# A change to a kernel

A Trainium2 kernel in raw Bass. Each change is traced through the code before it is run; then its result is given, and at the end why.

## The inputs

From the reference program:

~~~python
kernel_name = 'mk_flamingo_gated_d4_seqx_r8_c6f1cf'
~~~

The reference program's inputs, by name, type and shape:

~~~text
x: float32 [4, 256, 128]
ctx_1024: float32 [4, 256, 128]
mask_BxSxS2_bk0: bool [4, 256, 256]
g_xattn: float32 [4]
g_ffn: float32 [4]
L0_xattn_Wq: float32 [128, 128]
L0_xattn_Wk: float32 [128, 128]
L0_xattn_Wv: float32 [128, 128]
L0_xattn_Wo: float32 [128, 128]
L0_ffn_W_Q: float32 [128, 128]
L0_ffn_W_K: float32 [128, 128]
L0_ffn_W_O: float32 [128, 128]
L0_ffn_W_inv: float32 [128, 128]
L0_ffn_V_fwd: float32 [8, 128, 64]
L0_ffn_W_fwd: float32 [8, 128, 64]
L0_ffn_U_fwd: float32 [8, 128, 64]
L0_ffn_b_fwd: float32 [8, 128]
L0_ffn_V_inv: float32 [8, 128, 64]
L0_ffn_W_inv_exp: float32 [8, 128, 64]
L0_ffn_U_inv: float32 [8, 128, 64]
L0_ffn_b_inv: float32 [8, 128]
L0_ffn_router_w1: float32 [128, 128]
L0_ffn_router_b1: float32 [128]
L0_ffn_router_w2: float32 [8, 128]
L0_ffn_router_b2: float32 [8]
L0_ffn_alpha_bi: float32 []
L0_ffn_expert_bias: float32 [8]
L1_xattn_Wq: float32 [1024, 128]
L1_xattn_Wkv: float32 [2048, 128]
L1_xattn_Wo: float32 [128, 1024]
L1_xattn_nbias: float32 [1]
L1_ffn_centroids: float32 [8, 128]
L1_ffn_gamma: float32 [8, 128]
L1_ffn_beta: float32 [8, 128]
L1_ffn_W1: float32 [8, 512, 128]
L1_ffn_b1: float32 [8, 512]
L1_ffn_W2: float32 [8, 128, 512]
L1_ffn_b2: float32 [8, 128]
L2_ffn_kernel: float32 [128, 128]
L2_ffn_bias: float32 [128]
L2_ffn_a: float32 [128, 16]
L2_ffn_b: float32 [16, 128]
L3_xattn_ln_l_w: float32 [128]
L3_xattn_ln_l_b: float32 [128]
L3_xattn_ln_c_w: float32 [128]
L3_xattn_ln_c_b: float32 [128]
L3_xattn_Wq: float32 [128, 1024]
L3_xattn_Wkv: float32 [128, 2048]
L3_xattn_Wo: float32 [1024, 128]
L3_xattn_bo: float32 [128]
L3_ffn_gate_w: float32 [8, 128]
L3_ffn_gate_k: float32 [8, 128, 512]
L3_ffn_up_k: float32 [8, 128, 512]
L3_ffn_down_k: float32 [8, 512, 128]
L3_ffn_sh_gate: float32 [128, 256]
L3_ffn_sh_up: float32 [128, 256]
L3_ffn_sh_down: float32 [256, 128]
~~~

## The kernel

This version passes the check below. Parts that the changes do not touch are left out, as marked.

~~~python
from contextlib import ExitStack
import numpy as np
import concourse.bass as bass
from concourse import mybir
F32 = mybir.dt.float32
F32R = mybir.dt.float32r
U8 = mybir.dt.uint8
ALU = mybir.AluOpType
ACT = mybir.ActivationFunctionType
AX = mybir.AxisListType
P = 128
B, S, D = 4, 256, 128
T = B * S
NT = T // P
H = 16
HALF = 512
E = 8
BLK = 32
GH = P // BLK
NG = H // GH
DH8 = D // H
DH = 64
NQ = 4
QW = 4 * DH
NKT = 4
# ... lines 26 to 30 left out
SMALL = {}
N_SMALL = 0
# ... lines 33 to 39 stand in the diff
):
# ... lines 41 to 45 left out
W_B = 4 * QW
W_F1 = 1024
W_F3 = 1536
W_SH = 768
NF = 4
class Order:
    def __init__(self, eng, sem):
        self.eng, self.sem = eng, sem
# ... lines 54 to 60 left out
    def done(self, ins):
        ins.then_inc(self.sem, 1)
        if self.i is None:
            self.base += 1
        else:
            self.local += 1
        return ins
    def wait(self):
        self.eng.wait_ge(self.sem, self.base if self.i is None else self.i * self.per + (self.base + self.local))
    def step(self, ins):
        self.done(ins)
        self.wait()
START = 4
class Signal:
    def __init__(self, sem, per, passes):
# ... lines 76 to 82 stand in the diff
            return stack.enter_context(nc.sbuf_tensor(name, shape, dt))
        def sem(name):
            return stack.enter_context(nc.semaphore(name))
        sm = sb("small_operands", [P, N_SMALL])
        res = sb("residual", [P, NT, D])
        xn = sb("normed_tokens", [P, NT, D])
        xf = sb("normed_t", [P, T])
        xh = sb("normed_t_high", [P, T], F32R)
        xl = sb("normed_t_low", [P, T], F32R)
        out_t = sb("sublayer_out_t", [P, T])
        ctok = sb("context_tokens", [P, NT, D])
        ch = sb("context_t_high", [P, T], F32R)
        cl = sb("context_t_low", [P, T], F32R)
        gate = sb("tanh_gates", [P, 8])
# ... lines 97 to 106 left out
        Z = (Sums(""), Sums("_context"))
        raw_a = sb("raw_a", [P, E * W_F1])
        raw_b = sb("raw_b", [P, E * W_F3 + W_SH])
        RA0, RF0 = 0, NG * W_A
        RB3 = 0
        RB1, CAP = 0, NQ * W_B + 1024
# ... lines 113 to 117 left out
        def col(name, a=0, n=None):
            at, width = SMALL[name]
            return sm[:, at + a:at + (width if n is None else a + n)]
        ident = col("ident")
        ps = stack.enter_context(nc.psum_tensor("banks", [P, 8, HALF], F32))
        def bank(i, n=1):
            return ps[:, i, :] if n == 1 else ps[:, i:i + n, :].rearrange("p a b -> p (a b)")
        def half(t, h):
            return t[:, h * HALF:(h + 1) * HALF]
# ... lines 127 to 134 left out
        s_cv, s_cp, s_cr, s_cn, s_ct, s_cf, s_cl = [sem("context_" + n) for n in (
            "variance_ready", "power_ready", "factors_ready", "tile_ready", "half_transposed", "half_copied", "half_split")]
        s_gate = sem("gates_ready")
        s_ctx = sem("context_split")
        s_ve = sem("ln_variance_ready")
        s_pow = sem("ln_power_ready")
        s_xn = sem("ln_tile_ready")
        s_xt = sem("ln_half_transposed")
        s_xf = sem("ln_half_copied")
        s_xs = sem("ln_half_split")
        s_rt = sem("out_half_back")
# ... lines 146 to 155 left out
        def norm_stats(order, t0, z, src):
# ... lines 157 to 161 left out
            order.wait()
        def norm_sums(dve, order, n, h, src):
# ... lines 164 to 166 left out
            if n == 6:
                ins = nc.vector.tensor_scalar(z.ve[:, at], z.mv[:, at, 1], 1.0 + EPS, EPS * EPS, ALU.mult, ALU.add)
# ... lines 169 to 175 stand in the diff
            dve.wait_ge(s_pow, 2 * n + h + 1)
            order.step(nc.vector.tensor_tensor(rt[:, :], z.rs[:, at], z.rs[:, at], ALU.mult))
            order.step(nc.vector.scalar_tensor_tensor(out=rt[:, :], in0=rt[:, :], scalar=-0.5, in1=z.ve[:, at],
# ... lines 179 to 184 stand in the diff
        def norm_dve_tokens(dve, order, n, src, dst, meanwhile=None, tail=None, first=0, early=None):
            for h in range(first, 2):
                if tail is not None:
                    tail(h)
                norm_sums(dve, order, n, h, src)
            if early is not None:
                early()
            for h in range(2):
                norm_tiles(dve, order, n, h, src, dst)
            if meanwhile is not None:
                meanwhile()
# ... lines 196 to 198 left out
        def norm_half_pool(pool, n, h):
            z = Z[0]
            at = slice(4 * h, 4 * h + 4)
            pool.wait_ge(s_ve, 2 * n + h + 1)
            nc.gpsimd.tensor_tensor(z.rs[:, at], z.ve[:, at], mhalf[:, :], ALU.pow).then_inc(s_pow, 1)
        def stream(n, k=1):
            for _ in range(n):
# ... lines 206 to 212 stand in the diff
                    pe.wait_ge(s_ve, 2 * n + h + 1)
                    stream(6)
            for h in range(2):
# ... lines 216 to 222 stand in the diff
            for h in range(2):
                norm_half_act(act, m, h, f32, high, w, b, k)
        def norm_half_act(act, m, h, f32=True, high=None, w=None, b=None, k=4):
            act.wait_ge(s_xt, 2 * m + h + 1)
            act.wait_ge(s_xs, 2 * splits(m))
            if f32 and w is None:
                ins = nc.scalar.activation(half(xf, h), bank(k + h), ACT.Copy)
            elif f32:
                ins = nc.scalar.activation(half(xf, h), bank(k + h), ACT.Identity, bias=b, scale=w)
            if high is not None:
                ins = nc.scalar.activation(half(high, h), bank(k + h), ACT.Copy)
            ins.then_inc(s_xf, 1)
        def norm_dve_split(dve, order, m, hi, lo, from_bank=True, k=6):
            for h in range(2):
                norm_half_split(dve, order, m, h, hi, lo, from_bank, k)
        def norm_half_split(dve, order, m, h, hi, lo, from_bank=True, k=4):
# ... lines 239 to 250 left out
        def tokens_half(src, w, h):
            for t in range(4):
                last = nc.tensor.matmul(ps[:, 6 + h, t * P:(t + 1) * P],
                                        src[:, (4 * h + t) * P:(4 * h + t + 1) * P], w, start=True, stop=True)
            last.then_inc(s_rt, 1)
# ... lines 256 to 259 left out
        def back_half(dve, order, r, n, h, signal=None):
            dve.wait_ge(s_rt, 2 * r + h + 1)
            t = res[:, 4 * h:4 * h + 4, :].rearrange("p t d -> p (t d)")
            ins = nc.vector.scalar_tensor_tensor(out=t, in0=bank(6 + h), scalar=gate[:, n:n + 1], in1=t,
                                                 op0=ALU.mult, op1=ALU.add)
            if signal is None:
                order.step(ins)
            else:
                ins.then_inc(signal, 1)
        A = signals("a", NG, yp=4, y=4, v=2, mx=16, red=16, m2=2, mt=2, yf=2, s=8, p=8, pv=4,
                    raw=2, rt=2, att=2)
# ... lines 271 to 286 left out
        a_att = wf[:, 7168:8192].rearrange("p (t d) -> p t d", t=NT)
# ... lines 288 to 317 left out
        def small_pe(pe, c, m):
            def at(name, k):
                pe.wait_ge(A[name].sem, A[name].at(c, 0, k))
            def stream(n, k=5, at=0):
                for _ in range(n):
                    nc.tensor.matmul(ps[:, k, at:at + P], ident, ident, start=True, stop=True)
# ... lines 324 to 420 left out
            def last_slot():
# ... lines 422 to 429 left out
                for k in range(2, 4):
                    scores_ready(x, k)
# ... lines 432 to 440 stand in the diff
                    pe.wait_ge(s_qw, 1)
# ... lines 442 to 448 left out
            def fill(n):
                if c == 0 and n < NT:
# ... lines 451 to 456 stand in the diff
            for n in range(8):
                maxima(0, n)
                if n < 2:
                    rows(1, n)
# ... lines 461 to 465 left out
                fill(n)
# ... lines 467 to 472 stand in the diff
        def small_selectors(copy, k):
            return copy(a_sel[:, 1024 * k:1024 * (k + 1)], raw_b[:, RSEL[k]:RSEL[k] + 1024])
        def small_operands_act(act):
            act.wait_ge(ld["ctx_t"], 16)
            nc.scalar.activation(half(ch, 0), half(out_t, 0), ACT.Copy).then_inc(s_ch, 1)
            act.wait_ge(ld["a0"], 16)
            nc.scalar.activation(a_w[0], raw_a[:, RA0:RA0 + 2 * P], ACT.Copy).then_inc(s_aw, 1)
# ... lines 480 to 486 left out
        def small_act(act, c):
            vsrc = a_vall if c == 0 else ctok[:, :, :].rearrange("p t d -> p (t d)")
            vsrc = vsrc.rearrange("p (t d) -> p t d", t=NT)
            def at(name, k):
                act.wait_ge(A[name].sem, A[name].at(c, 0, k))
# ... lines 492 to 510 left out
                nc.scalar.activation(half(a_raw, x % 2), bank(4), ACT.Copy).then_inc(A["raw"].sem, 1)
# ... lines 512 to 529 left out
                    value_tiles(x + 1)
# ... lines 531 to 536 stand in the diff
                act.wait_ge(s_va, 1)
            else:
                act.wait_ge(ld["ctx_tok"], 16)
            act.wait_ge(s_ainit, c + 1)
            for x in range(2):
                value_tiles(x)
# ... lines 543 to 548 stand in the diff
                act.wait_ge(s_ot, 2)
                small_out_copy(lambda dst, src: nc.scalar.activation(dst, src, ACT.Copy), 1)
# ... lines 551 to 564 left out
            def at(name, k):
                dve.wait_ge(A[name].sem, A[name].at(c, 0, k))
# ... lines 567 to 592 left out
                    .then_inc(A["att"].sem, 1)
# ... lines 594 to 615 left out
            pe.wait_ge(A["att"].sem, A["att"].at(0, NG, h - 1))
# ... lines 617 to 644 left out
        def context_tiles_act(act, h):
            act.wait_ge(s_cr, 1)
            for t in range(4 * h, 4 * h + 4):
                nc.scalar.activation(ctok[:, t, :], ctok[:, t, :], ACT.Identity, bias=Z[1].ve[:, t:t + 1],
                                     scale=Z[1].rs[:, t:t + 1]).then_inc(s_cn, 1)
        def context_pe(pe):
            for h in range(2):
                for t in range(4 * h, 4 * h + 4):
# ... lines 653 to 664 stand in the diff
        class Count:
            def __init__(self, name, total):
                self.sem, self.total = sem("w_" + name), total
            def wait(self, eng, c, n):
                if n > 0:
                    eng.wait_ge(self.sem, c * self.total + n)
        NG8 = 8 * NQ
# ... lines 672 to 678 stand in the diff
        w_v = wf[:, 0:2048].rearrange("p (t c) -> p t c", t=NT)
# ... lines 680 to 683 left out
        w_rows = nc.dram_tensor("reciprocal_rows", (2 * 8, S), F32, kind="Internal").ap()
# ... lines 685 to 690 stand in the diff
                last = mm3(ps[:, k, t * QW:(t + 1) * QW], (ch[:, tile], cl[:, tile]),
                           [v[:, 2 * QW:3 * QW] for v in w_w[i % 2]])
            last.then_inc(W["vp"].sem, 1)
        def wide_first_values_pe(pe, c, h):
            W["w"].wait(pe, c, 2)
            if c:
                pe.wait_ge(s_cl, h + 1)
            for n in range(2 * h, 2 * h + 2):
                wide_values(0, n, n)
        def wide_first_tiles_act(act, c, h):
            for m in range(2 * h, 2 * h + 2):
                W["vp"].wait(act, c, m + 1)
                nc.scalar.activation(w_v[:, 2 * m:2 * m + 2, :].rearrange("p t c -> p (t c)"),
                                     bank(m), ACT.Copy).then_inc(W["va"].sem, 1)
        def wide_pe(pe, c, n, m, raw, r0):
            def at(name, n):
                W[name].wait(pe, c, n)
# ... lines 708 to 740 left out
                last.then_inc(W["pv"].sem, 1)
# ... lines 742 to 764 stand in the diff
                if i < LAST:
# ... lines 766 to 772 stand in the diff
                                                wo, start=p == 0 and t == 0, stop=p == 1 and t == 3)
                last.then_inc(W["o"].sem, 1)
            def pair(x):
                values(2 * x)
                values(2 * x + 1)
# ... lines 778 to 805 left out
            def last_body(i):
                x = 4 * i
                pair(x)
                next_scores(x)
# ... lines 810 to 840 stand in the diff
# ... lines 841 to 848 left out
            def at(name, n):
                W[name].wait(act, c, n)
# ... lines 851 to 901 left out
        def wide_pool(pool, c):
            def add(g):
                W["p"].wait(pool, c, g + 1)
                W["dn"].wait(pool, c, g // 2)
                v = w_p[g % 3].rearrange("p (h k q) -> p h k q", h=2, k=2)
                nc.gpsimd.tensor_tensor(w_ps[g % 2].rearrange("p (h q) -> p h q", h=2), v[:, :, 0, :],
                                        v[:, :, 1, :], ALU.add).then_inc(W["ps"].sem, 1)
            def normalise(i, k):
                W["rb"].wait(pool, c, 32 * (i + 1))
                W["pvc"].wait(pool, c, 4 * i + 4)
                v = w_pv[c][i % 2][k]
                r = w_rb[c].rearrange("p (b k q) -> p k b q", b=2, k=4)[:, k]
                nc.gpsimd.tensor_tensor(v.rearrange("p (b q) -> p b q", b=2), v.rearrange("p (b q) -> p b q", b=2), r,
                                        ALU.mult).then_inc(W["nm"].sem, 1)
            for g in range(NG8):
                add(g)
# ... lines 918 to 924 stand in the diff
                W["row"].wait(sp, c, 16 * (i + 1))
                W["nm"].wait(sp, c, 4 * i)
# ... lines 927 to 932 stand in the diff
            wide_weights_high(dve, c, i, raw, r0)
            wide_weights_low(dve, c, i, raw, r0)
        def wide_weights_high(dve, c, i, raw, r0):
            qkv = raw[:, i * W_B + r0:i * W_B + r0 + 3 * QW]
            W["qk"].wait(dve, c, 8 * (i - 1))
# ... lines 938 to 942 left out
        def wide_dve(dve, order, c, raw, r0, second, clear, between, spare):
            def at(name, n):
                W[name].wait(dve, c, n)
            def low(x):
                h = x % 2
                at("eh", 2 * x + 1)
                nc.vector.tensor_tensor(half(w_q[1], h), bank(6), half(w_q[0], h).bitcast(F32), ALU.subtract)\
                    .then_inc(W["el"].sem, 1)
                at("eh", 2 * x + 2)
                nc.vector.tensor_tensor(half(w_k[1], h), bank(7), half(w_k[0], h).bitcast(F32), ALU.subtract)\
                    .then_inc(W["el"].sem, 1)
            def bound(g):
# ... lines 955 to 958 left out
                if c == 0:
                    ins = nc.vector.scalar_tensor_tensor(
                        out=v, in0=s, scalar=w_floor, op0=ALU.max, op1=ALU.min,
                        in1=cap[:, g % 4, :, :].rearrange("p k q -> p (k q)").unsqueeze(1).to_broadcast((P, 2, HALF)))
                else:
# ... lines 964 to 984 stand in the diff
                r = xn[:, 4 * h:4 * h + 4, :].rearrange("p t d -> p (t d)")
                nc.vector.tensor_tensor(r, r, bank(6 + h), ALU.add).then_inc(W["acc"].sem, 1)
            def pair(x):
                bound(2 * x + 2)
                bound(2 * x + 3)
            def body(i):
                for k in range(4):
                    x = 4 * i + k
                    low(x + 2)
# ... lines 994 to 1000 stand in the diff
                if i:
                    add(i - 1, 0)
# ... lines 1003 to 1006 left out
                reciprocal(i)
            def last_body(i):
# ... lines 1009 to 1030 stand in the diff
            second()
# ... lines 1032 to 1037 stand in the diff
        def tokens_in(dve, order, n, src, halves=(0, 1)):
            for h in halves:
                r = res[:, 4 * h:4 * h + 4, :].rearrange("p t d -> p (t d)")
                s = src[:, 4 * h:4 * h + 4, :].rearrange("p t d -> p (t d)")
                order.done(nc.vector.scalar_tensor_tensor(out=r, in0=s, scalar=gate[:, n:n + 1], in1=r,
                                                          op0=ALU.mult, op1=ALU.add))
            order.wait()
# ... lines 1045 to 1053 left out
        def split_stack(order, w, at, last=False):
            hi, lo = stk[:, :, at:at + E], stk[:, :, at + E:at + 2 * E]
            order.step(nc.vector.tensor_copy(hi.bitcast(F32R), w))
            ins = nc.vector.tensor_tensor(lo.bitcast(F32R), w, hi, ALU.subtract)
# ... lines 1058 to 1080 left out
        def softmax_act(act, n, scale=1.0, src=lg, dst=ex):
            act.wait_ge(s_lx, n + 1)
            nc.scalar.activation(dst, src, ACT.Exp, scale=scale).then_inc(s_le, 1)
        def logits_pe(src, w, k, at=0, ready=None):
# ... lines 1085 to 1153 left out
            def at(i, name, k):
                pe.wait_ge(F[name].sem, F[name].at(0, i, k))
# ... lines 1156 to 1225 left out
            def at(i, name, k):
                dve.wait_ge(F[name].sem, F[name].at(0, i, k))
# ... lines 1228 to 1277 left out
        s_gb, s_gd = sem("f1_bias_product"), sem("f1_bias_shifted")
# ... lines 1279 to 1287 left out
        def passes(eng, body, stacked=None):
            if stacked is not None:
                body(0, False, stacked)
# ... lines 1291 to 1303 stand in the diff
            def up(i, n):
# ... lines 1305 to 1311 left out
                def at(name, k):
                    pe.wait_ge(G[name].sem, G[name].at(0, i, k))
# ... lines 1314 to 1320 left out
                    last.then_inc(G["dn"].sem, 1)
# ... lines 1322 to 1342 left out
                def at(name, k):
                    act.wait_ge(G[name].sem, G[name].at(0, i, k))
# ... lines 1345 to 1364 left out
                    pool.wait_ge(G["acc"].sem, G["acc"].at(0, i, n - 1))
                    nc.gpsimd.tensor_tensor(half(out_t, h), half(out_t, h), g_t[h], ALU.add).then_inc(G["acc"].sem, 1)
            passes(pool, body)
        def f1_piece(dve, i, s, k):
# ... lines 1369 to 1377 left out
            elif k == 2:
                dve.wait_ge(G["w"].sem, G["w"].at(0, i, 5 * s + 1))
                ins = nc.vector.scalar_tensor_tensor(out=lo[:, 0:512], in0=w1, scalar=gam,
                                                     in1=hi[:, 0:512].bitcast(F32), op0=ALU.mult, op1=ALU.subtract)
            elif k == 3:
                dve.wait_ge(G["w"].sem, G["w"].at(0, i, 5 * s + 2))
                ins = nc.vector.tensor_tensor(lo[:, 512:1024], w2, hi[:, 512:1024].bitcast(F32), ALU.subtract)
            else:
                nc.vector.tensor_copy(g_b1[s], expert("b1", NF))
# ... lines 1387 to 1391 left out
                f1_piece(dve, 0, 0, k)
# ... lines 1393 to 1399 stand in the diff
            pick_max(order, oh, lg, t1, mcol)
            nc.vector.tensor_copy(lg, mcol.unsqueeze(2).to_broadcast((P, NT, E))).then_inc(s_lx, 1)
# ... lines 1402 to 1408 left out
                def at(name, k):
                    dve.wait_ge(G[name].sem, G[name].at(0, i, k))
# ... lines 1411 to 1432 left out
                dve.wait_ge(G["dn"].sem, G["dn"].at(0, i, 4 * q + 4))
                dve.wait_ge(G["cc"].sem, G["cc"].at(0, i, s + 1))
                dve.wait_ge(G["acc"].sem, G["acc"].at(0, i, q - 1))
# ... lines 1436 to 1442 left out
        q_w = sb("quant_weights", [P, D])
        s_qm, s_qa, s_ql, s_qw = [sem("quant_" + n) for n in ("row_max", "all_max", "low_rank", "ready")]
        def quant_pool(pool):
            pool.wait_ge(s_qm, 1)
            nc.gpsimd.partition_all_reduce(q_s[1][:, :], q_s[0][:, :], P, bass.bass_isa.ReduceOp.max).then_inc(s_qa, 1)
# ... lines 1448 to 1462 stand in the diff
            dve.wait_ge(s_qa, 1)
            dve.wait_ge(s_ql, 1)
            scale, inv, w = q_s[2][:, :], q_s[3][:, :], q_w[:, :]
# ... lines 1466 to 1501 left out
                def at(name, k):
                    pe.wait_ge(K[name].sem, K[name].at(0, i, k))
# ... lines 1504 to 1510 left out
                        .then_inc(K["dn"].sem, 1)
# ... lines 1512 to 1534 left out
            def at(i, name, k):
                act.wait_ge(K[name].sem, K[name].at(0, i, k))
# ... lines 1537 to 1564 left out
                    pool.wait_ge(K["acc"].sem, K["acc"].at(0, i, n - 1))
                    nc.gpsimd.tensor_tensor(half(out_t, h), half(out_t, h), k_t[h], ALU.add).then_inc(K["acc"].sem, 1)
# ... lines 1567 to 1585 left out
        def f3_dve(dve, order):
# ... lines 1587 to 1598 left out
            def at(i, name, k):
                dve.wait_ge(K[name].sem, K[name].at(0, i, k))
            def low(i, n):
                at(i, "ah", n + 1)
                at(i, "dn", n - 1)
                nc.vector.tensor_tensor(k_a[n % 2][1], k_af[n % 2], k_a[n % 2][0].bitcast(F32), ALU.subtract)\
                    .then_inc(K["al"].sem, 1)
# ... lines 1606 to 1615 left out
            def next_weights(i, s, k, last_pass):
# ... lines 1617 to 1623 left out
                elif k < 2:
# ... lines 1625 to 1628 left out
                    else:
                        dve.wait_ge(s_kw, 1)
                        ins = nc.vector.tensor_tensor(lo, w, hi.bitcast(F32), ALU.subtract)
# ... lines 1632 to 1669 left out
        def _(sp):
# ... lines 1671 to 1677 left out
            sp.dma_start(raw_b[:, RSEL[0]:RSEL[0] + 1024], sel[:, 0:1024]).then_inc(ld["sel"], 16)
            sp.dma_start(raw_b[:, RSEL[1]:RSEL[1] + 1024], sel[:, 1024:2048]).then_inc(ld["sel"], 16)
# ... lines 1680 to 1682 left out
            load(raw_b[:, RB1:RB1 + NQ * W_B], wb1, "b1")
            load(ctok[:, :, :], ctx_tok, "ctx_tok")
# ... lines 1685 to 1697 stand in the diff
            sp.wait_ge(s_out, 32)
        @block.gpsimd
        def _(pool):
# ... lines 1701 to 1714 left out
            f1_pool(pool)
# ... lines 1716 to 1723 stand in the diff
            wide_pool(pool, 1)
# ... lines 1725 to 1728 left out
        def _(act):
# ... lines 1730 to 1745 left out
            act.wait_ge(G["dn"].sem, G["dn"].at(0, PASSES, 0))
            for k in range(2):
# ... lines 1748 to 1758 stand in the diff
        @block.vector
        def _(dve):
# ... lines 1761 to 1763 left out
            norm_dve_tokens(dve, order, 0, res, xn, None, lambda h: dve.wait_ge(ld[("x", "x1")[h]], 16))
            small_context_dve(dve)
            small_project_dve(dve)
            dve.wait_ge(s_gate, 1)
# ... lines 1768 to 1773 stand in the diff
                mask_floor(dve, order)
# ... lines 1775 to 1783 left out
            def wide_half(c, n, h):
                W["acc"].wait(dve, c, 2 * LAST + h + 1)
                tokens_in(dve, order, n, xn, (h,))
            def wide_first(c, n, k):
# ... lines 1788 to 1796 stand in the diff
            tokens_in(dve, order, 3, xn)
            norm_dve_tokens(dve, order, 4, res, xn, None, lambda h: back_half(dve, order, 2, 3, h))
            norm_dve_split(dve, order, 4, xh, xl, k=4)
            def second_weights():
# ... lines 1801 to 1822 stand in the diff
# ... lines 1823 to 1827 left out
        def _(pe):
# ... lines 1829 to 1839 left out
            norm_pe(pe, 3, 3)
# ... lines 1841 to 1854 stand in the diff
def tokens_first(a):
# ... lines 1856 to 1859 left out
        for low in range(2):
# ... lines 1861 to 1873 left out
    build(nc, out=out, **aps)
# ... lines 1875 to 1877 left out
def layout(v):
    f = np.float32
    sm = np.zeros((P, N_SMALL), f)
    def put(name, a, rows=slice(None)):
        at, width = SMALL[name]
# ... lines 1883 to 1895 stand in the diff
    put("gates", np.stack([v["g_xattn"], v["g_ffn"]], 1).reshape(1, 8))
# ... lines 1897 to 1926 left out
    wf0 = np.zeros((P, NKT, 2, W_F0), f)
# ... lines 1928 to 1944 left out
    wf1 = np.zeros((P, E, W_F1), f)
    wf1[:, :, :512] = v["L1_ffn_W1"].transpose(2, 0, 1)
    wf1[:, :, 512:] = v["L1_ffn_W2"].reshape(E, D, NF, P).transpose(3, 0, 2, 1).reshape(P, E, NF * D)
    wf3 = np.zeros((P, E * W_F3 + W_SH), f)
# ... lines 1949 to 1957 left out
    arrays = dict(
        x=tokens_first(v["x"]), ctx_tok=tokens_first(c), ctx_t=np.ascontiguousarray(c.reshape(T, D).T),
        mask=np.ascontiguousarray(v["mask_BxSxS2_bk0"].reshape(B, S, 2, P).transpose(3, 0, 2, 1)).reshape(P, 2 * T),
        small=sm,
        wa0=np.concatenate([v["L0_xattn_Wq"].T, v["L0_xattn_Wk"].T], 1),
        sel=selectors(),
        wf0=wf0.reshape(P, 2 * NKT * W_F0),
        wb1=wide(v["L1_xattn_Wq"].T, kv1[:w].T, kv1[w:].T, v["L1_xattn_Wo"].T),
# ... lines 1966 to 1970 stand in the diff
~~~

## The check

Each version is built for the chip and then run in the instruction-level simulator with its race detector on. The run must end, and the outputs must be finite and agree with the reference within bounds. A version can fail by a data race, a semaphore race, a deadlock, NaN or inf, wrong values, a read of memory that it has not written, or a refusal by the build. The simulator fills memory that was never written with NaN and refuses most reads of bytes that still belong to an earlier tile.

## Change 1, to the kernel above

~~~diff
--- before.py
+++ after.py
@@ -33,7 +33,7 @@
 for _name, _width in (
     ("ident", P), ("wv0", P), ("one_rows", 1), ("inv_n", 2 * NT),
     ("iota", E), ("gates", 8), ("nbias", 1), ("alpha", 1), ("rb2", E), ("ebias", E), ("rb1", 1),
-    ("spread", 2 * P), ("den_ones", 5 * BLK), ("gamma", E), ("beta", E), ("b1", 4 * E), ("b2", E),
+    ("den_ones", 4 * BLK), ("gamma", E), ("beta", E), ("b1", 4 * E), ("b2", E),
     ("quant_bias", P), ("ln_l_w", 1), ("ln_l_b", 1), ("ln_c_w", 1), ("ln_c_b", 1), ("bo", P),
     ("centroids", E), ("gate_w", E), ("router_w2", E), ("b_experts", P), ("W_Q", P), ("W_K", P), ("W_inv", P),
     ("router_w1", P), ("W_O", P), ("wo0", P), ("quant_w", P), ("lora_a", P), ("lora_b", P), ("sel_e", E * P),
@@ -76,7 +76,7 @@
         self.sem, self.per, self.passes = sem, per, passes
     def at(self, call, i, k):
         return i * self.per + (call * self.per * self.passes + k + START)
-def build(nc, x, ctx_tok, ctx_t, mask, small, wa0, wf0, wb1, wf1, sel, wb3, wf3, out):
+def build(nc, x, ctx_tok, ctx_t, mask, small, wa0, wf0, wb1, wf1, sel, wb3, wf3, spreads, out):
     stack = ExitStack()
     with stack:
         def sb(name, shape, dt=F32):
@@ -169,7 +169,7 @@
             else:
                 ins = nc.vector.tensor_scalar(z.ve[:, at], z.mv[:, at, 1], EPS, None, ALU.add)
             ins.then_inc(s_ve, 1)
-        def norm_tiles(dve, order, n, h, src, dst):
+        def norm_factors(dve, order, n, h):
             z = Z[0]
             at = slice(4 * h, 4 * h + 4)
             dve.wait_ge(s_ve, 2 * n + h + 1)
@@ -179,6 +179,9 @@
                                                       op0=ALU.mult, op1=ALU.mult))
             order.step(nc.vector.scalar_tensor_tensor(out=z.rs[:, at], in0=rt[:, :], scalar=1.5, in1=z.rs[:, at],
                                                       op0=ALU.add, op1=ALU.mult))
+        def norm_tiles(dve, order, n, h, src, dst):
+            norm_factors(dve, order, n, h)
+            z = Z[0]
             for t in range(4 * h, 4 * h + 4):
                 nc.vector.tensor_scalar(dst[:, t, :], src[:, t, :], z.mv[:, t, 0:1], z.rs[:, t:t + 1],
                                         ALU.subtract, ALU.mult).then_inc(s_xn, 1)
@@ -206,7 +209,8 @@
                 nc.tensor.matmul(ps[:, k, 0:P], ident, ident, start=True, stop=True)
         def norm_pe(pe, n, m, src=xn, k=6):
             if n == 3:
-                f1_shifts_pe(pe, range(4, 8))
+                f1_shifts_pe(pe, range(6, 8))
+                stream(14, 4)
             elif n in (4, 7):
                 stream(6)
                 for h in range(2):
@@ -216,7 +220,7 @@
                 norm_half_pe(pe, n, h, src, k)
         def norm_half_pe(pe, n, h, src=xn, k=4):
             for t in range(4 * h, 4 * h + 4):
-                pe.wait_ge(s_xn, NT * n + t + 1)
+                pe.wait_ge(s_xn, NT * (n - (n > 5)) + t + 1)
                 last = nc.tensor.transpose(ps[:, k + h, (t % 4) * P:(t % 4 + 1) * P], src[:, t, :], ident)
             last.then_inc(s_xt, 1)
         def norm_act(act, m, f32=True, high=None, w=None, b=None, k=6):
@@ -432,9 +436,13 @@
                     scores(x, k, 0, 1)
                 if c == 0:
                     small_out_transposes(pe, 0)
+                else:
+                    raw_half_pe(pe, 0)
                 values(x, 0)
                 if c == 0:
                     small_out_product(pe, 0)
+                else:
+                    quant_half_pe(pe, 0)
                 values(x, 1)
                 sums_back(x)
                 if c == 0:
@@ -451,6 +459,8 @@
                     value_product(n)
                 stream(2 if c or n >= NT else 1, 0)
             pe.wait_ge(s_sel, 2 * c + 2)
+            if c:
+                quant_centre_pe(pe)
             for k in range(2):
                 rows(0, k)
                 stream(3, 6)
@@ -467,6 +477,8 @@
             maxima(1, 0)
             maxima_back(0)
             stream(6, 3)
+            if c:
+                pe.wait_ge(s_qc, 1)
             for x in range(STEPS - 1):
                 slot(x)
             last_slot()
@@ -531,6 +543,8 @@
             for x in range(2):
                 stacked(x, 0)
                 stacked(x, 1)
+            if c:
+                quant_centre_act(act)
             if c == 0:
                 act.wait_ge(s_vp, 1)
                 nc.scalar.activation(a_vall, bank(4, 2), ACT.Copy).then_inc(s_va, 1)
@@ -543,6 +557,7 @@
             for x in range(STEPS):
                 slot(x)
             if c:
+                raw_half_act(act, 0)
                 context_tiles_act(act, 0)
             sums(STEPS - 1)
             if c == 0:
@@ -653,12 +668,11 @@
                     pe.wait_ge(s_cn, t + 1)
                     last = nc.tensor.transpose(ps[:, 2 * h, (t % 4) * P:(t % 4 + 1) * P], ctok[:, t, :], ident)
                 last.then_inc(s_ct, 1)
-        def context_act(act):
-            for h in range(2):
-                act.wait_ge(s_ct, h + 1)
-                w, b = col("ln_c_w"), col("ln_c_b")
-                nc.scalar.activation(half(out_t, h), bank(2 * h), ACT.Identity, bias=b, scale=w)
-                nc.scalar.activation(half(ch, h), bank(2 * h), ACT.Identity, bias=b, scale=w).then_inc(s_cf, 1)
+        def context_act(act, h):
+            act.wait_ge(s_ct, h + 1)
+            w, b = col("ln_c_w"), col("ln_c_b")
+            nc.scalar.activation(half(out_t, h), bank(2 * h), ACT.Identity, bias=b, scale=w)
+            nc.scalar.activation(half(ch, h), bank(2 * h), ACT.Identity, bias=b, scale=w).then_inc(s_cf, 1)
         def context_low(pool, h):
             pool.wait_ge(s_cf, h + 1)
             nc.gpsimd.tensor_tensor(half(cl, h), half(out_t, h), half(ch, h).bitcast(F32), ALU.subtract).then_inc(s_cl, 1)
@@ -672,7 +686,7 @@
         LAST = NQ - 1
         W = {n: Count(n, t) for n, t in dict(
             w=2 * NQ, qk=NG8, eh=NG8, el=NG8, vp=4 * NQ, va=4 * NQ, s=NG8, y=NG8, p=NG8, ps=NG8, pv=NG8, pvc=4 * NQ,
-            dn=4 * NQ, rec=LAST + 4, row=16 * LAST, rb=32 * LAST, sp=4, nm=4 * LAST, at=4, o=2 * NQ, acc=2 * NQ).items()}
+            dn=4 * NQ, rec=NQ, row=16 * LAST, rb=32 * LAST, sp=4, nm=4 * LAST, at=4, o=2 * NQ, acc=2 * NQ).items()}
         w_q = (wr[:, 0:1024], wr[:, 1024:2048])
         w_k = (wr[:, 2048:3072], wr[:, 3072:4096])
         w_w = [(wr[:, a:a + 768], wr[:, a + 768:a + 1536]) for a in (7680, 4096)]
@@ -685,6 +699,8 @@
         w_pv = [[[t[:, a + 512 * k:a + 512 * (k + 1)] for k in range(4)] for t, a in ((wf, 6144), (s, 2048))]
                 for s in w_side]
         w_rec, w_den = xf[:, 0:S], xf[:, S:2 * S]
+        SPREAD = (0, 2, 1, 3)
+        s_spread = sem("spreads_loaded")
         def wide_values(i, n, k):
             for t in range(2):
                 tile = slice((2 * n + t) * P, (2 * n + t + 1) * P)
@@ -742,23 +758,19 @@
             def denominators(x):
                 i, k = x // 4, x % 4
                 at("ps", 2 * x + 2)
-                gathered = i < LAST
                 if k == 0:
                     at("rec", i)
-                elif not gathered:
-                    at("at", k)
                 for h in range(2):
                     for b in range(2):
                         r = BLK * (2 * h + b)
-                        last = nc.tensor.matmul(ps[r:r + BLK, 5, 0:S], col("den_ones", BLK * (k if gathered else 4), BLK),
+                        last = nc.tensor.matmul(ps[r:r + BLK, 5, 0:S], col("den_ones", BLK * k, BLK),
                                                 w_ps[b][:, h * S:(h + 1) * S],
-                                                start=not gathered or k == 0, stop=not gathered or k == 3)
+                                                start=k == 0, stop=k == 3, skip_group_check=True)
                 last.then_inc(W["dn"].sem, 1)
             def spread(k):
-                at("rec", LAST + k + 1)
                 for b in range(2):
-                    last = nc.tensor.matmul(ps[:, 5, b * S:(b + 1) * S], col("spread", b * P, P), w_rec,
-                                            start=True, stop=True)
+                    at_k = r0 + (2 * k + b) * P
+                    last = nc.tensor.matmul(ps[:, k, b * S:(b + 1) * S], raw[:, at_k:at_k + P], w_rec, start=True, stop=True)
                 last.then_inc(W["sp"].sem, 1)
             def output(i, h):
                 at("acc", 2 * (i - 1) + h + 1)
@@ -766,7 +778,7 @@
                     at("nm", 4 * i + 2 * h + 2)
                 for p in range(2):
                     if i == LAST:
-                        at("at", 2 * p + h + 1)
+                        at("at", 2 * h + p + 1)
                     wo = raw[:, i * W_B + r0 + 3 * QW + p * P:i * W_B + r0 + 3 * QW + (p + 1) * P]
                     for t in range(4):
                         last = nc.tensor.matmul(ps[:, 6 + h, t * P:(t + 1) * P], w_pv[c][i % 2][2 * p + h][:, t * P:(t + 1) * P],
@@ -810,31 +822,28 @@
                 denominators(x)
                 project(x + 3)
                 pair(x + 1)
-                spread(0)
                 next_scores(x + 1)
                 denominators(x + 1)
+                if c == 0:
+                    f1_shifts_pe(pe, range(0, 3))
                 pair(x + 2)
-                spread(1)
                 next_scores(x + 2)
                 denominators(x + 2)
+                if c == 0:
+                    f1_shifts_pe(pe, range(3, 6))
                 output(i - 1, 0)
                 pair(x + 3)
-                spread(2)
+                denominators(x + 3)
                 output(i - 1, 1)
-                denominators(x + 3)
-                if c == 0:
-                    f1_shifts_pe(pe, range(0, 2))
-                output(i, 0)
-                if c == 0:
-                    f1_shifts_pe(pe, range(2, 4))
-                spread(3)
-                output(i, 1)
-            pe.wait_ge(s_ve, 2 * n + 1)
-            stream(6, 6)
+                pe.wait_ge(s_spread, 16 * (c + 1))
+                at("rec", NQ)
+                for k in SPREAD:
+                    spread(k)
+                for h in range(2):
+                    output(i, h)
             norm_half_pe(pe, n, 0)
             pe.wait_ge(s_xs, 2 * splits(m) + 1)
             project(0)
-            stream(4, 5)
             norm_half_pe(pe, n, 1)
             at("va", 2)
             scores(0)
@@ -918,7 +927,7 @@
                 i, k = g // 8 - 1, {3: 0, 4: 2, 5: 1, 6: 3}.get(g % 8)
                 if i >= 0 and k is not None:
                     normalise(i, k)
-        def wide_spread(sp, c):
+        def wide_spread(sp, c, raw, r0):
             for i in range(LAST):
                 W["rec"].wait(sp, c, i + 1)
                 sp.dma_start(w_rows, w_rec[0:P:DH8, :]).then_inc(W["row"].sem, 16)
@@ -927,6 +936,9 @@
                 for h in range(2):
                     rows = w_rows[8 * h:8 * (h + 1), :].rearrange("r q -> (r q)").unsqueeze(0)
                     sp.dma_start(w_rb[c][DH * h:DH * (h + 1), :], rows.to_broadcast((DH, 8 * S))).then_inc(W["rb"].sem, 16)
+                if i == 1:
+                    W["o"].wait(sp, c, 2)
+                    sp.dma_start(raw[:, r0:r0 + 8 * P], spreads).then_inc(s_spread, 16)
         def wide_weights(dve, c, i, raw, r0, loaded=None):
             if loaded is not None:
                 dve.wait_ge(loaded, 16)
@@ -964,21 +976,20 @@
                     ins = nc.vector.tensor_scalar(v, s, -8.0 * CLIP, 8.0 * CLIP, ALU.max, ALU.min)
                 ins.then_inc(W["y"].sem, 1)
             def reciprocal(n):
-                at("dn", 4 * n + 4 if n < LAST else 3 * LAST + n + 1)
-                if 0 < n <= LAST:
+                at("dn", 4 * n + 4)
+                if n > 0:
                     at("rb", 32 * n)
-                elif n > LAST:
-                    at("sp", n - LAST)
                 if c == 0:
                     order.step(nc.vector.tensor_scalar(w_den, ps[:, 5, 0:S], IEPS, None, ALU.add))
                     nc.vector.reciprocal(w_rec, w_den).then_inc(W["rec"].sem, 1)
                 else:
                     nc.vector.reciprocal(w_rec, ps[:, 5, 0:S]).then_inc(W["rec"].sem, 1)
-            def normalise(k):
-                at("sp", k + 1)
+            def normalise(n):
+                k = SPREAD[n]
+                at("sp", n + 1)
                 at("pvc", 4 * LAST + k + 1)
                 v = w_pv[c][LAST % 2][k]
-                nc.vector.tensor_tensor(v, v, bank(5), ALU.mult).then_inc(W["at"].sem, 1)
+                nc.vector.tensor_tensor(v, v, bank(k), ALU.mult).then_inc(W["at"].sem, 1)
             def add(i, h):
                 at("o", 2 * i + h + 1)
                 at("acc", 2 * i + h)
@@ -994,7 +1005,6 @@
                     pair(x)
                     if x == 0:
                         wide_weights(dve, c, 1, raw, r0)
-                        clear()
                 ahead = i + 2 < NQ
                 if ahead:
                     wide_weights_high(dve, c, i + 2, raw, r0)
@@ -1009,22 +1019,17 @@
                 x = 4 * i
                 low(x + 2)
                 pair(x)
+                low(x + 3)
+                pair(x + 1)
+                pair(x + 2)
+                add(i - 1, 0)
                 reciprocal(LAST)
-                normalise(0)
-                pair(x + 1)
-                reciprocal(LAST + 1)
-                low(x + 3)
-                normalise(1)
-                pair(x + 2)
-                reciprocal(LAST + 2)
-                add(i - 1, 0)
                 spare(0)
-                normalise(2)
                 add(i - 1, 1)
-                reciprocal(LAST + 3)
+                for n in range(4):
+                    normalise(n)
                 spare(1)
                 add(i, 0)
-                normalise(3)
                 between()
                 add(i, 1)
             low(0)
@@ -1032,6 +1037,7 @@
             bound(0)
             bound(1)
             low(1)
+            clear()
             for i in range(LAST):
                 body(i)
             last_body(LAST)
@@ -1291,13 +1297,13 @@
             with eng.Fori(0 if stacked is None else 1, PASSES - 1) as i:
                 body(i, False)
             body(PASSES - 1, True)
-        def f1_shifts_pe(pe, experts, k=1):
+        def f1_shifts_pe(pe, experts):
             pe.wait_ge(ld["f1"], 16)
             for e in experts:
                 for f in range(NF):
-                    last = nc.tensor.matmul(ps[:, k, e * NF + f:e * NF + f + 1],
+                    last = nc.tensor.matmul(ps[:, 5, S + e * NF + f:S + e * NF + f + 1],
                                             raw_a[:, e * W_F1 + f * P:e * W_F1 + (f + 1) * P], col("beta", e, 1),
-                                            start=True, stop=True)
+                                            start=False, stop=True, skip_group_check=True)
             last.then_inc(s_gb, 1)
         def f1_pe(pe, m):
             logits_pe(xf, col("centroids"), 5, ready=2 * m + 1)
@@ -1393,7 +1399,7 @@
         def f1_shifts_dve(dve):
             dve.wait_ge(s_gb, 3)
             b1 = col("b1")
-            nc.vector.tensor_tensor(b1, b1, ps[:, 1, 0:E * NF], ALU.add).then_inc(s_gd, 1)
+            nc.vector.tensor_tensor(b1, b1, ps[:, 5, S:S + E * NF], ALU.add).then_inc(s_gd, 1)
         def f1_dve(dve, order):
             dve.wait_ge(s_lg, 3)
             order.step(nc.vector.tensor_copy(lg, ps[:, 5, 0:NT * E].rearrange("p (t e) -> p t e", t=NT)))
@@ -1448,15 +1454,48 @@
         def quant_pe(pe, k):
             pe.wait_ge(ld["rest"], 16)
             nc.tensor.matmul(ps[:, k, 0:D], col("lora_a"), col("lora_b"), start=True, stop=True).then_inc(s_ql, 1)
+        s_ra, s_qd, s_qp, s_qc = [sem("quant_" + n) for n in ("tokens_ready", "means_out_ready", "centred", "centred_copied")]
+        q_c = sb("quant_centred", [P, D])
+        q_g = sb("quant_factors", [P, NT])
+        def quant_centre_pe(pe):
+            pe.wait_ge(s_qd, 1)
+            pe.wait_ge(s_qw, 1)
+            nc.tensor.matmul(ps[:, 4, 0:D], q_c[:, :], q_w[:, :], start=True, stop=True).then_inc(s_qp, 1)
+        def quant_centre_act(act):
+            act.wait_ge(s_qp, 1)
+            nc.scalar.activation(q_c[:, :], ps[:, 4, 0:D], ACT.Copy).then_inc(s_qc, 1)
+        def att_in(dve, h):
+            dve.wait_ge(A["att"].sem, A["att"].at(1, NG, h - 1))
+            r, s = [t[:, 4 * h:4 * h + 4, :].rearrange("p t d -> p (t d)") for t in (res, a_att)]
+            nc.vector.scalar_tensor_tensor(out=r, in0=s, scalar=gate[:, 4:5], in1=r, op0=ALU.mult, op1=ALU.add)                .then_inc(s_ra, 1)
+            dve.wait_ge(s_ra, h + 1)
+        def raw_half_pe(pe, h):
+            pe.wait_ge(s_ra, h + 1)
+            for t in range(4 * h, 4 * h + 4):
+                last = nc.tensor.transpose(ps[:, 7 - 2 * h, (t % 4) * P:(t % 4 + 1) * P], res[:, t, :], ident)
+            last.then_inc(s_xt, 1)
+        def raw_half_act(act, h):
+            act.wait_ge(s_xt, 2 * 5 + h + 1)
+            nc.scalar.activation(half(xf, h), bank(7 - 2 * h), ACT.Copy).then_inc(s_xf, 1)
         def quant_half_pe(pe, h):
-            pe.wait_ge(s_qw, 1)
+            pe.wait_ge(s_qc, 1)
             pe.wait_ge(s_xf, 2 * 5 + h + 1)
-            nc.tensor.matmul(bank(6 + h).rearrange("p (t d) -> p t d", t=4), ident,
-                             col("quant_bias").unsqueeze(1).to_broadcast((P, 4, D)), start=True, stop=False)
-            for t in range(4):
-                last = nc.tensor.matmul(ps[:, 6 + h, t * P:(t + 1) * P], xf[:, (4 * h + t) * P:(4 * h + t + 1) * P],
-                                        q_w[:, :], start=False, stop=t == 3)
-            last.then_inc(s_rt, 1)
+            tokens_half(xf, q_c[:, :], h)
+        def quant_bias(dve, order, h):
+            dve.wait_ge(s_xt, 2 * 5 + h + 1)
+            r = res[:, 4 * h:4 * h + 4, :]
+            order.step(nc.vector.scalar_tensor_tensor(out=r, in0=col("quant_bias").unsqueeze(1).to_broadcast((P, 4, D)),
+                                                      scalar=gate[:, 5:6], in1=r, op0=ALU.mult, op1=ALU.add))
+        def quant_half(dve, order, h):
+            norm_factors(dve, order, 5, h)
+            at = slice(4 * h, 4 * h + 4)
+            order.step(nc.vector.tensor_scalar(q_g[:, at], Z[0].rs[:, at], gate[:, 5:6], None, ALU.mult))
+            dve.wait_ge(s_rt, 2 * 3 + h + 1)
+            for t in range(4 * h, 4 * h + 4):
+                order.done(nc.vector.scalar_tensor_tensor(out=res[:, t, :], in0=ps[:, 6 + h, (t % 4) * P:(t % 4 + 1) * P],
+                                                          scalar=q_g[:, t:t + 1], in1=res[:, t, :],
+                                                          op0=ALU.mult, op1=ALU.add))
+            order.wait()
         def quant_dve_max(dve):
             nc.vector.tensor_reduce(q_s[0][:, :], col("quant_w"), AX.X, ALU.max, apply_absolute_value=True).then_inc(s_qm, 1)
         def quant_dve(dve, order):
@@ -1685,13 +1724,13 @@
             sp.wait_ge(s_aw, 2)
             sp.wait_ge(F["u"].sem, F["u"].at(0, NKT, 0))
             load(raw_a[:, :], wf1, "f1")
-            wide_spread(sp, 0)
+            wide_spread(sp, 0, raw_b, RB1)
             sp.wait_ge(G["w"].sem, G["w"].at(0, PASSES, 0))
             load(raw_a[:, RB3:RB3 + NQ * W_B], wb3, "b3")
             W["acc"].wait(sp, 0, 2 * NQ)
             sp.wait_ge(s_sel, 4)
             load(raw_b[:, :], wf3, "f3")
-            wide_spread(sp, 1)
+            wide_spread(sp, 1, raw_a, RB3)
             for h in range(2):
                 sp.wait_ge(s_res, h + 1)
                 sp.dma_start(out[:, 4 * h:4 * h + 4, :], res[:, 4 * h:4 * h + 4, :]).then_inc(s_out, 16)
@@ -1716,8 +1755,8 @@
             small_pool(pool, 1)
             norm_pool(pool, 4)
             norm_half_pool(pool, 5, 0)
+            norm_half_pool(pool, 5, 1)
             context_low(pool, 0)
-            norm_half_pool(pool, 5, 1)
             norm_half_pool(pool, 6, 0)
             context_low(pool, 1)
             norm_half_pool(pool, 6, 1)
@@ -1748,11 +1787,11 @@
                 small_selectors(lambda dst, src: nc.scalar.activation(dst, src, ACT.Copy), k).then_inc(s_sel, 1)
             norm_act(act, 4, f32=False, high=xh, k=4)
             small_act(act, 1)
-            norm_half_act(act, 5, 0)
-            context_act(act)
-            wide_first_tiles_act(act, 1, 0)
-            norm_half_act(act, 5, 1)
-            wide_first_tiles_act(act, 1, 1)
+            context_act(act, 0)
+            raw_half_act(act, 1)
+            context_act(act, 1)
+            for h in range(2):
+                wide_first_tiles_act(act, 1, h)
             wide_act(act, 1, ACT.Exp, 0.0, lambda h: norm_half_act(act, 6, h, w=col("ln_l_w"), b=col("ln_l_b")))
             norm_act(act, 7, high=xh)
             f3_act(act)
@@ -1768,6 +1807,7 @@
             def quant_first():
                 dve.wait_ge(ld["rest"], 16)
                 quant_dve_max(dve)
+                nc.vector.tensor_scalar(q_c[:, :], ident, -1.0 / D, None, ALU.add).then_inc(s_qd, 1)
             def first_out():
                 dve.wait_ge(s_ot, 1)
                 small_out_copy(nc.vector.tensor_copy, 0)
@@ -1788,9 +1828,8 @@
                 wide_half(c, n, 0)
                 norm_sums(dve, order, k, 0, res)
             wide_dve(dve, order, 0, raw_b, RB1, lambda: None, lambda: order.step(nc.vector.memset(xn[:, :, :], 0.0)), lambda: wide_first(0, 2, 3), lambda k: f1_first(dve, k))
-            norm_dve_tokens(dve, order, 3, res, xn, None, lambda h: wide_half(0, 2, h), 1)
+            norm_dve_tokens(dve, order, 3, res, xn, None, lambda h: wide_half(0, 2, h), 1, lambda: f1_shifts_dve(dve))
             norm_dve_split(dve, order, 3, xh, xl)
-            f1_shifts_dve(dve)
             dve.wait_ge(s_gd, 1)
             f1_piece(dve, 0, 0, 4)
             f1_dve(dve, order)
@@ -1801,22 +1840,20 @@
                 dve.wait_ge(A["yp"].sem, A["yp"].at(1, NG, 0))
                 wide_weights(dve, 1, 0, raw_a, RB3, ld["b3"])
             def first_att():
-                dve.wait_ge(A["att"].sem, A["att"].at(1, NG, -1))
-                tokens_in(dve, order, 4, a_att, (0,))
+                att_in(dve, 0)
                 norm_sums(dve, order, 5, 0, res)
-                norm_tiles(dve, order, 5, 0, res, xn)
+                quant_bias(dve, order, 0)
+                quant_half(dve, order, 0)
             small_dve(dve, order, 1, lambda: None, (second_weights, first_att))
-            dve.wait_ge(A["att"].sem, A["att"].at(1, NG, 0))
-            tokens_in(dve, order, 4, a_att, (1,))
+            att_in(dve, 1)
             norm_sums(dve, order, 5, 1, res)
-            back_half(dve, order, 3, 5, 0)
             norm_sums(dve, order, 6, 0, res)
-            norm_tiles(dve, order, 5, 1, res, xn)
-            norm_tiles(dve, order, 6, 0, res, xn)
-            back_half(dve, order, 3, 5, 1)
+            quant_bias(dve, order, 1)
+            quant_half(dve, order, 1)
             norm_sums(dve, order, 6, 1, res)
+            for h in range(2):
+                norm_tiles(dve, order, 6, h, res, xn)
             norm_half_split(dve, order, 6, 0, xh, xl, False)
-            norm_tiles(dve, order, 6, 1, res, xn)
             wide_dve(dve, order, 1, raw_a, RB3, lambda: norm_half_split(dve, order, 6, 1, xh, xl, False),
                      lambda: order.step(nc.vector.tensor_copy(xn[:, :, :], col("bo").unsqueeze(1).to_broadcast((P, NT, D)))), lambda: wide_first(1, 6, 7), lambda k: f3_first(dve, k))
             norm_dve_tokens(dve, order, 7, res, xn, None, lambda h: wide_half(1, 6, h), 1)
@@ -1841,14 +1878,11 @@
             f1_pe(pe, 3)
             norm_pe(pe, 4, 4, k=4)
             small_pe(pe, 1, 4)
-            norm_half_pe(pe, 5, 0)
             context_pe(pe)
-            quant_half_pe(pe, 0)
-            wide_first_values_pe(pe, 1, 0)
-            stream(6, 7)
-            norm_half_pe(pe, 5, 1)
+            raw_half_pe(pe, 1)
             quant_half_pe(pe, 1)
-            wide_first_values_pe(pe, 1, 1)
+            for h in range(2):
+                wide_first_values_pe(pe, 1, h)
             wide_pe(pe, 1, 6, 6, raw_a, RB3)
             norm_pe(pe, 7, 7)
             f3_pe(pe, 7)
@@ -1883,13 +1917,12 @@
         sm[rows, at:at + width] = a
     r = np.arange(P)
     put("ident", np.eye(P, dtype=f))
-    c = np.arange(2 * P)
-    put("spread", (r[:, None] == BLK * (2 * (c[None, :] % P // DH) + c[None, :] // P)).astype(f))
-    d = np.zeros((5, BLK), f)
+    spreads = np.concatenate([r[:, None] == BLK * (2 * (r[None, :] // DH) + b) + DH8 * k for k in range(4) for b in range(2)],
+                             1).astype(f)
+    d = np.zeros((4, BLK), f)
     for k in range(4):
         d[k, DH8 * k:DH8 * (k + 1)] = 1
-    d[4] = 1
-    put("den_ones", d.reshape(1, 5 * BLK))
+    put("den_ones", d.reshape(1, 4 * BLK))
     put("one_rows", ((r % BLK == 24) | (r % BLK == 25)).astype(f)[:, None])
     put("inv_n", np.tile(np.stack([f(1) / (r + 1).astype(f), f(1) / (P + r + 1).astype(f)], 1), (1, NT)))
     put("iota", np.arange(E, dtype=f)[None, :])
@@ -1966,5 +1999,6 @@
         wf1=wf1.reshape(P, E * W_F1),
         wb3=wide(v["L3_xattn_Wq"], kv3[:, :w], kv3[:, w:], v["L3_xattn_Wo"]),
         wf3=wf3,
+        spreads=spreads,
     )
     return arrays
~~~

### Trace

**Step 1. The hunks.**
- SMALL loses `spread`, and `den_ones` shrinks to four blocks. A DRAM input `spreads` is added.
- `norm_factors` is split out of `norm_tiles`. `norm_pe` at n=3 does shifts 6..7 and streams into bank 4. The `s_xn` target becomes `NT * (n - (n > 5))`.
- `small_pe`/`small_act` at c=1 gain raw and quant halves (banks 7, 6) and the centring product (bank 4; `s_qd`, `s_qp`, `s_qc`).
- `context_act` is split per half.
- Wide: `rec` total is NQ; spreads go to banks 0..3 from `raw`; `s_spread` is new; `at` order follows `SPREAD`; `clear()` moves earlier; a DMA overwrites `raw[:, r0:r0+1024]`.
- F1 shifts move from bank 1 to bank 5 columns 256..287 with `start=False`.
- Quant is rewritten: `att_in`, `raw_half_*`, `quant_bias`, `quant_half`. DVE, PE, ACT and Pool programs are reordered. The layout builds `spreads`.

**Step 2. Denominators and the spread matrix.** For k, `den_ones` is one on columns 8k..8k+7, so rows 32(2h+b)+8k.. get the sum for group k. The four k products accumulate over disjoint rows, with k==0 starting. Each matmul touches one quadrant, so its start clears only that quadrant. In the layout, `==` binds looser than `+`, so the test is r == 32(2(m//64)+b)+8k, and the block order 2k+b matches `at_k`. All 128 rows of `w_rec` are finite, since every row belongs to some k, so zeros times unused rows stay zero. The values agree.

**Step 3. Do the shifts in bank 5 add onto stale data?** The last `denominators(x)` has k==0 and starts in all four quadrants, clearing the bits of the whole bank. Shifts 0..2 come after `denominators(x + 1)`, 3..5 after `denominators(x + 2)`, and 6..7 in `norm_pe(3)`. Later denominators set bits only on columns 0..255. The spreads now use banks 0..3, so no start reaches bank 5 before shifts 6..7. Per the Trainium skill's PSUM page, a write onto a clear bit overwrites; each column is written once. The values are right.

**Step 4. Does DVE touch bank 5 meanwhile?** `denominators(x)` waits `at("rec", i)`, so the previous reciprocal is over. `reciprocal(LAST)` waits dn 16, after shifts 0..5 in PE order. Shifts 6..7 come after `at("rec", NQ)`. `f1_shifts_dve` waits `s_gb` 3 (three increments still) and sits in `early`, before `norm_tiles`. The logits that restart bank 5 need the `xf` made from those tiles, so the read precedes them. No collision.

**Step 5. Do spreads hit banks 0..3 with readers alive?** DVE issues `pair(x)`, `pair(x+1)`, `pair(x+2)` before `reciprocal(LAST)`; with x=12 that is bounds up to 31, the last. PE waits rec 4. The bank map of `values` is left out; the bank-4 use is inferred from nothing printed. Prior P·V results are copied before `normalise`, which waits `pvc` 12+k+1. On the printed lines this closes.

**Step 6. Order of `at`.** `SPREAD` is 0,2,1,3. Output h=0 uses k=0 (at 1) and k=2 (at 2); h=1 uses k=1 (at 3) and k=3 (at 4). `2 * h + p + 1` gives 1,2,3,4. The sp waits n+1 match too. Totals: rec 4, dn 16, sp 4, at 4, so the c=1 bases agree.

**Step 7. Is the spread DMA overwriting live weights?** Group 0 occupies columns 0..1023 of `raw`: q, k, v and Wo. SP at i==1 waits o ≥ 2, both outputs of group 0. The earlier q/k/v reads fed those products. The load completes 16 and PE waits 16(c+1). At c=0 the f3 load over `raw_b` waits all `acc`. SP stalls on `o` only after its rb DMAs for i=1, and group 0's output needs rb 32 only, so there is no cycle.

**Step 8. The moved `clear()`.** It overwrites `xn` after `low(1)`. `low(1)` waits eh 3, which follows `project(1)`. PE prints `project(0)`, then `norm_half_pe(pe, n, 1)`, then `scores(0)`; the second half's projection needs that half split, hence transposed. At c=1 `second()` also waits on the second half. The reads of `xn` are done.

**Step 9. Signal counts around call 5.** `s_xn` reaches 40 after norms 0..4; norm 6 needs 41..48, and 8·5+t+1 gives that. `s_xt` reaches 10, raw halves make 11 and 12, norm 6 makes 13 and 14. `s_xf` follows with one increment per half on ACT. `s_rt` for r=3 is 7 and 8. `s_ve`: DVE issues (5,0), (5,1), (6,0), (6,1), and Pool consumes in that order. Moving `norm_half_pool(5,1)` ahead of `context_low(0)` lets `quant_half(1)` proceed.

**Step 10. The quant algebra.** `q_c` is I − 1/D, symmetric, so the product is the column-centred weight. The transposed raw residual times it is (res − mean)·W; the factor rs·gate goes on per token through `q_g`, and bias·gate is added separately. `norm_factors` still gives rs of var+EPS for n=5. Equal up to rounding.

**Step 11. Hazards on `res`.** `att_in` waits its own `s_ra`. PE transposes after `s_ra`; `quant_bias` waits `s_xt` 11+h before rewriting. `quant_half` steps `q_g`, then waits `s_rt`, and ends in `order.wait()`. `norm_sums(6, 0)` reads half 0 after that. `z.ve` columns 4..7 are rewritten by `norm_sums(6,1)` only after `quant_half(1)`.

**Step 12. Banks of the quant work.** Bank 7 (raw 0) is copied by ACT before quant 1 writes it: `quant_half_pe(1)` waits `s_xf` 12. Bank 5 (raw 1) is freed by the same wait. Banks 6 and 7 return to `project` only after `s_xn` 41, issued after `quant_half(1)`. Bank 4 holds the centring product until `s_qc`, awaited before the slots; c=0 holds its value product there in the same window. The readers of banks 6 and 7 inside `small_pe` are left out.

**Step 13. A cycle in the last small slot?** DVE `first_att` now waits for `quant_half_pe(0)`, which follows `values(x, 0)` and ACT's `raw_half_act(act, 0)`, itself after all ACT slots. This holds unless DVE owes work for step 7's scores after `first_att`. The awaited count is 2·NG−1 = 7, the seventh of eight `att`; PE requests the last step's scores before `raw_half_pe(pe, 0)` (`scores_ready(x, k)` precedes). DVE's own slot order is left out, so this stays a residual risk.

**Step 14. ACT and PE at the end of small.** PE: context transposes, raw 1, quant 1. ACT: `context_act(0)`, raw 1, `context_act(1)`. Each PE item precedes its consumer. `wide_first_values_pe` waits `s_cl` h+1, which covers reuse of banks 0 and 2.

**Step 15. Build.** SMALL drops 288 columns per partition while `q_c` and `q_g` add 136. Five semaphores are added. Matmul operands are fp32 in SBUF, outputs at most 512 columns. The removed `c = np.arange(2 * P)` is not what the later `tokens_first(c)` wants, so `c` is set in left-out lines.

**Step 16. Weighing.** No printed line yields a fault. The riskiest new access is the `start=False` shift write in bank 5, closed by `start=k == 0` in `denominators(x)` and by the `early` read. The next is DVE's wait in `first_att`, not fully visible. The forecast is a pass.

Verdict before the run: it passes the check (chance of passing: 77 in 100).

### Result

The version failed with a data race.

~~~text
PsumBankConflict: PSUM bank conflict (core 0): PE WRITE(banks) and the earlier Activation READ(banks) both use PSUM bank 4, partitions 0-31, and nothing orders them: the earlier instruction is Activation instruction #350 and engine PE is only synchronized with Activation instructions through #349.
Prior Instruction I-1341 : ACT Activation wait:S[ln_half_split]>=8 out=[dt.float32r@normed_t_high_set:[[1024, 128], [1, 512]]] in=[dt.float32@banks_set+2048:[[4096, 128], [1, 512]], 0, 1, 0] func=ActivationFunctionType.Copy  update:S[ln_half_copied]++1
Current Instruction I-7313 :  PE Matmult wait:S[quant_ready]>=1 out=[dt.float32@banks_set+2048:[[4096, 128], [1, 128]]] in=[dt.float32@quant_weights_set:[[128, 128], [1, 128]], dt.float32@quant_centred_set:[[128, 128], [1, 128]]] start_tensor_calc=True stop_tensor_calc=True tile_size=(128, 128) tile_position=(0, 0)  update:S[quant_centred]++1
~~~

## Trying a fix

The message sets PE's I-7313, the centring product of `quant_centre_pe` into `ps[:, 4, 0:D]`, against Activation's I-1341 (#350), which copies bank 4 into `xh`. The latter is half 0 of `norm_act(act, 4, f32=False, high=xh, k=4)`; PE knows Activation only through #349. The change's call of `quant_centre_pe` follows only waits for `s_sel`, `s_qd` and `s_qw`. Activation issues the selectors before that norm, so `s_sel` cannot cover it. Step 12 compared with call 0, but call 4 transposes into banks 4 and 5. `norm_dve_split(dve, order, 4, xh, xl, k=4)` likely reads bank 4 too. PE must await both readers: `s_xf` at 2·4+1 = 9 and `s_xs` at 2·`splits(4)`+1 = 9, since the message's 8 is 2·`splits(4)`. Waiting beside the product keeps its place and bank.

~~~diff
--- before.py
+++ after.py
@@ -1459,4 +1459,6 @@
         q_g = sb("quant_factors", [P, NT])
         def quant_centre_pe(pe):
+            pe.wait_ge(s_xf, 2 * 4 + 1)
+            pe.wait_ge(s_xs, 2 * splits(4) + 1)
             pe.wait_ge(s_qd, 1)
             pe.wait_ge(s_qw, 1)
~~~

Both readers of bank 4's first half now finish before the product starts. Neither wait should close a cycle: `norm_pe(pe, 4, 4, k=4)` precedes `small_pe(pe, 1, 4)`, and Activation and DVE issue their norm-4 work before their small parts. No count or space total changes. The remaining risk is a second conflict that this one hid, above all in banks 5 to 7 in the last small slot, whose readers are partly left out; a pass is still likelier. Chance of passing: 70 in 100.

The patched version passed the check.

The run confirms that no reported conflict remains; the patched version was not run on a chip. The patch cures the fault and keeps the product before `rows(0, k)`. The purpose of the `s_xs` wait, to cover a read of bank 4 by DVE's split, rests on left-out lines. PE's later work there waits for that split too; whether left-out lines of `small_pe` already made it wait is not shown. Forecast, "banks 5 to 7 in the last small slot": the new bank-5 write, `raw_half_pe(pe, 1)`, follows `small_pe`.

## Why change 1 failed

The deciding rule is the message's, and the Trainium skill's PSUM page gives it for the chip: two engines on one bank and quadrant at once raise `PSUM_COLLISION`. Colliding reads mostly return wrong data, and an early write also destroys transposed tokens. A chip run could be harmed (not run). Before the change, `value_product` ran at `c == 0` only, and no printed line of `small_pe` at `c == 1` wrote bank 4 before the slots.

The trace in hindsight. Step 12 failed. It said "Bank 4 holds the centring product until `s_qc`, awaited before the slots; c=0 holds its value product there in the same window." It checked who uses bank 4 afterwards and not who still reads it beforehand. The windows differ as well: `value_product` runs in `fill(n)`, after `rows(0, k)`, while the centring product stands before them.

Step 16's "No printed line yields a fault" is therefore false too. Step 5 rests on left-out lines, as it says itself, and the run that passed reported no conflict there. Step 13's risk of a cycle did not come true: the patched version keeps the wait in `first_att`, and its run ended.

To carry over. When a change adds a matmul into a PSUM bank, list the last accesses by other engines, reads and writes, to that bank in the quadrants that the matmul writes, and find the wait, direct or through another engine, that orders PE after each. A semaphore that the other engine raises before its access does not cover that access.
